# A change to a kernel

A Trainium2 kernel in raw Bass. Each change is traced through the code before it is run; then its result is given, and at the end why.

## The inputs

The reference program's inputs, by name, type and shape:

~~~text
dense_ctx: float32 [512, 16]
ids: int32 [512, 39]
tbl_0: float32 [125000, 16]
tbl_1: float32 [1000, 16]
tbl_2: float32 [1250, 16]
tbl_3: float32 [12500, 16]
tbl_4: float32 [1250, 16]
tbl_5: float32 [1000, 16]
tbl_6: float32 [125000, 16]
tbl_7: float32 [1250, 16]
tbl_8: float32 [1000, 16]
tbl_9: float32 [1000, 16]
tbl_10: float32 [1000, 16]
tbl_11: float32 [12500, 16]
tbl_12: float32 [125000, 16]
tbl_13: float32 [12500, 16]
tbl_14: float32 [1250, 16]
tbl_15: float32 [125000, 16]
tbl_16: float32 [12500, 16]
tbl_17: float32 [1250, 16]
tbl_18: float32 [1250, 16]
tbl_19: float32 [125000, 16]
tbl_20: float32 [1250, 16]
tbl_21: float32 [1250, 16]
tbl_22: float32 [12500, 16]
tbl_23: float32 [1000, 16]
tbl_24: float32 [12500, 16]
tbl_25: float32 [125000, 16]
tbl_26: float32 [1250, 16]
tbl_27: float32 [125000, 16]
tbl_28: float32 [12500, 16]
tbl_29: float32 [125000, 16]
tbl_30: float32 [125000, 16]
tbl_31: float32 [1250, 16]
tbl_32: float32 [1000, 16]
tbl_33: float32 [125000, 16]
tbl_34: float32 [1000, 16]
tbl_35: float32 [125000, 16]
tbl_36: float32 [12500, 16]
tbl_37: float32 [1250, 16]
tbl_38: float32 [12500, 16]
W_top1: float32 [272, 512]
b_top1: float32 [512]
W_top2: float32 [512, 256]
b_top2: float32 [256]
W_top3: float32 [256, 1]
L0_rec_W0: float32 [1521, 128]
L0_rec_W1: float32 [4992, 128]
~~~

## The kernel

This version passes the check below. Parts that the changes do not touch are left out, as marked.

~~~python
from contextlib import ExitStack
import concourse.bass as bass
import concourse.mybir as mybir
import numpy as np
F = 39
D = 16
B = 512
O = 128
P = 128
TILES = B // P
PARTS = 3
R = PARTS * F
PAIRS = F * (F + 1) // 2
PT = -(-PAIRS // P)
REST = PAIRS - (PT - 1) * P
REST_AT = (0, F, 2 * F)
REST_LO = 64
REST_ROWS = 96
ROWS = [P] * (PT - 1) + [REST_ROWS]
assert REST <= F and REST_AT[1] >= 32 and REST_AT[1] + REST <= REST_LO <= REST_AT[2] and REST_AT[2] + REST <= REST_ROWS
CH = 512
CB = CH // D
CPT = P // CB
CHUNKS = TILES * CPT
SUBS = CH // P
SB = P // D
GW = F + 1
STEPS = CHUNKS * PT
SPT = CPT * PT
LAG = 5
B_RING = 2
DIRECT = [[1, 4], [2, 5], [], []]
WHOLE = 2
Z_LAG = 2
Z_RING = Z_LAG + 2
LEAD = 1
RING = LAG + 2
LOOK_P = 125
LOOK_MAX = 1250
LOOKS = [19, 19, 6, 6]
LOOK_SPLIT = 9
IDS_GROUP = 4
CUTS = [[19, 34], [27, 34], [24, 32], [22, 30]]
MATCH_RING = 4
EARLY = 4
NEXT_AT = [0, 17, 47]
NEXT_STEPS = [20, 32, 29]
W1_PIECES = 3
W0_AT = 2
COPY_XI = PT - 1 + LAG
TURN_XI = COPY_XI + 2
REST_XI = TURN_XI + 1
G_AT = [TURN_XI + 4 + 2 * r for r in range(CH // P)]
TURN_A = 1
REST_XT = TURN_A + 1
FILL_A = 4
LAST = STEPS - PT + G_AT[-1] + 1
EMBED_AT = [3, SPT + 2]
SPLIT_AT = [9, 16, 23]
X_AT = [25, 26]
A_AT = 27
S2_AT = SPT - PT + G_AT[-1] + 1
S2_STEPS = [SPT - 2] * (TILES - 2) + [12]
MLP_AT = S2_AT + SPT * (TILES - 2) + 16
HID1, HID2, DC = 512, 256, 16
H1T, H2T = HID1 // P, HID2 // P
CTX_CHUNK = 6
CTX_AT = 9 * PT
CTX_ROWS = 96
XJ = 2
def direct(s):
    return s % PT in DIRECT[s // (CPT * PT)]
SPLITS = [sum(not direct(q) for q in range(s)) for s in range(STEPS)]
DIRECT_STEPS = [s for s in range(STEPS) if direct(s)]
def chunk_at(s, offset):
    i, rest = divmod(s - offset, PT)
    return i if rest == 0 and 0 <= i < CHUNKS else None
def release(bt, number):
    if bt == 0:
        return 0
    if bt == 1:
        return number - EARLY + 1
    return NEXT_AT[bt - 1] + number * NEXT_STEPS[bt - 1] // (F - LOOKS[bt])
def build(nc, ids, row_numbers, small_tables, tables, order, dense_t, w0_pair, w0_mirror, w1,
          wt1, bt1, wt2, bt2, wt3, select, ident16, ident32, out):
    f32, bf16, f32r, i32 = mybir.dt.float32, mybir.dt.bfloat16, mybir.dt.float32r, mybir.dt.int32
    ACT, ALU = mybir.ActivationFunctionType, mybir.AluOpType
# ... lines 88 to 90 left out
    classes = []
# ... lines 92 to 97 left out
    assert LOOKS[0] == LOOKS[1] == small and LOOKS[2] == LOOKS[3] <= classes[0][1]
    look_banks = [(0, LOOK_SPLIT), (LOOK_SPLIT, small)]
    ids_groups = [[(lo, min(lo + IDS_GROUP, n)) for lo in range(0, n, IDS_GROUP)] for n in LOOKS]
    ids_before = [sum(len(g) for g in ids_groups[:bt]) for bt in range(TILES + 1)]
    groups = [list(zip([0] + cuts, cuts + [F])) for cuts in CUTS]
    looks = [(0, *classes[0]), (0, *classes[1]), (2, 0, LOOKS[2])]
    look_class = [0, 1, 0]
    look_blocks = [class_blocks[k] for k in look_class]
    first_match = [sum(look_blocks[:j]) for j in range(len(looks) + 1)]
    split_no = {}
    for bt in range(TILES):
# ... lines 109 to 111 left out
    with ctx:
        def sb(name, shape, dt=f32):
            return ctx.enter_context(nc.sbuf_tensor(name, shape, dt))
        def bank(name):
            return ctx.enter_context(nc.psum_tensor(name, [P, 512], f32))
        def sem(name):
            return ctx.enter_context(nc.semaphore(name))
# ... lines 119 to 124 left out
        xa = sb("xa", [P, 2, P, D])
        sel = sb("sel", [R, PT + 1, P], bf16)
        id16 = sb("id16", [P, P], bf16)
# ... lines 128 to 142 left out
        w1_sb = sb("w1_sb", [O, F, O])
# ... lines 144 to 147 left out
        wt1_sb = sb("wt1_sb", [P, 2, HID1])
        wt1c_sb = sb("wt1c_sb", [CTX_ROWS, HID1], f32r)
        wt2_sb = sb("wt2_sb", [P, H1T, HID2])
# ... lines 151 to 155 left out
        h2 = hidden[:, H1T * B:(H1T + H2T) * B].rearrange("p (k b) -> p k b", b=B)
        y_sb = sb("y_sb", [1, B])
        numbers = sb("numbers", [LOOK_P, sum(class_blocks)])
        g_mem = g[:, :, :, :].rearrange("p s m b -> p (s m b)")
        homes = [[g_mem, 2 * GW * P], [xa[:, :, :, :].rearrange("p k b d -> p (k b d)"), 2 * P * D],
                 [w1_sb[:, :, :].rearrange("p m o -> p (m o)"), F * O], [z[:, :, :].rearrange("p k c -> p (k c)"), Z_RING * CH],
                 [wt1_sb[:, :, :].rearrange("p k h -> p (k h)"), 2 * HID1], [wt2_sb[:, :, :].rearrange("p k h -> p (k h)"), H1T * HID2]]
        def lodge(size):
            home = next(h for h in homes if h[1] >= size)
            mem = home[0][:, 0:size]
            home[0], home[1] = home[0][:, size:], home[1] - size
            return mem
        table, table_top = [], []
        for (lo, hi), c in zip(classes, class_blocks):
            mem = lodge(PARTS * (hi - lo) * c * D)[0:LOOK_P]
            table.append(mem.rearrange("p (k c) -> p k c", k=PARTS))
            table_top.append(mem.bitcast(bf16).rearrange("p (k n c d h) -> p k n c d h", k=PARTS, n=hi - lo, d=D, h=2))
        mem = lodge(2 * TILES * F)
        ids_f = mem.rearrange("p (h c) -> p h c", h=2)
        ids_top = mem.bitcast(bf16).rearrange("p (h t f w) -> p h t f w", h=2, t=TILES, w=2)
        ids16 = []
        for t, lo, hi in looks:
            ids16.append(lodge(2 * (hi - lo) * P // 2)[0:LOOK_P].bitcast(mybir.dt.int16).rearrange(
                "p (t n b) -> p t n b", t=2, b=P))
        one_hot_mem = {k: [lodge((looks[k][2] - looks[k][1]) * P) for c in range(MATCH_RING)] for k in (1, 0)}
        one_hot_mem[2] = one_hot_mem[0]
        one_hot = [[mem[0:LOOK_P, 0:(hi - lo) * P].bitcast(bf16).rearrange("p (t n b) -> p t n b", t=2, b=P)
                    for mem in one_hot_mem[k]] for k, (t, lo, hi) in enumerate(looks)]
        b_bank = [bank(f"b_bank{j}") for j in range(B_RING)]
        l1_bank = [bank(f"l1_bank{j}") for j in range(2)]
        turn_bank = bank("turn_bank")
        xi_bank = bank("xi_bank")
        g_bank = bank("g_bank")
        s2_bank = bank("s2_bank")
        turn_banks = [turn_bank, xi_bank, l1_bank[1]]
        ids_banks = [*l1_bank, turn_bank, xi_bank, g_bank]
        looked_banks = [b_bank, l1_bank, [g_bank], [s2_bank]]
        ids_in = sem("ids_in")
        turner_in = sem("turner_in")
        numbers_in = sem("numbers_in")
        table_in = [sem(f"table_in{k}") for k in range(len(classes))]
# ... lines 197 to 199 left out
        ids_turned = sem("ids_turned")
        ids_taken = sem("ids_taken")
        matched = sem("matched")
        looked_up = sem("looked_up")
        embedded = sem("embedded")
# ... lines 205 to 211 left out
        ctx_rounded = sem("ctx_rounded")
        ctx_split = sem("ctx_split")
        zero_src = sem("zero_src")
        rest1 = sem("rest1")
        rest2 = sem("rest2")
        turn_filled = [sem(f"turn_filled{k}") for k in range(3)]
        turn_taken = [sem(f"turn_taken{k}") for k in range(3)]
# ... lines 219 to 226 left out
        product = sem("product")
# ... lines 228 to 242 left out
        fills = [[("x", 0, 0)], [("x", 0, 1)], [("a", 0, 0)]]
        for s in range(LAST):
            bt, v = divmod(s, SPT)
            if (i := chunk_at(s, TURN_A)) is not None:
                fills[0].append(("xt", i, 0))
            for k, at in enumerate(X_AT):
                if bt + 1 < TILES and v == at:
                    fills[k].append(("x", bt + 1, k))
            if (i := chunk_at(s, TURN_XI)) is not None:
                fills[1].append(("xi", i, 0))
            if (i := chunk_at(s, FILL_A)) is not None and (i + 1) % CPT:
                fills[0].append(("a", i + 1, 0))
            if bt + 1 < TILES and v == A_AT:
                fills[0].append(("a", CPT * (bt + 1), 0))
        fill = {job: (k, n) for k, jobs in enumerate(fills) for n, job in enumerate(jobs)}
        def after(sems, *job):
            k, n = fill[job]
            return sems[k], n + 1
        GATE = [0, 3 * P, B]
        MLP_MM = H1T + H2T + 1
        mlp_bank = [*b_bank, l1_bank[0], s2_bank, *b_bank]
        @block.gpsimd
        def _(pool):
            pool.wait_ge(ids_in, 16)
            for bt in range(TILES):
                for k, (lo, hi) in enumerate(groups[bt]):
                    for n in range(max(lo, LOOKS[bt]), hi):
                        number = n - LOOKS[bt]
                        if bt == 1 and number == 0:
                            pool.wait_ge(looked_up, first_match[2])
                        if (step := release(bt, number)) > 0:
                            pool.wait_ge(product, step)
                        nc.gpsimd.indirect_dma_start(
                            feat[:, bt % 2, 0, n * D:(n + 1) * D], None, tables[order[n]],
                            bass.IndirectOffsetOnAxis(ids_sb[:, bt, order[n]:order[n] + 1], 0)
                        ).then_inc(gathered[bt, k], 16)
        @block.sync
        def _(sp):
            sp.dma_start(ids_sb[:], ids).then_inc(ids_in, 16)
            sp.dma_start(id16[:], ident16).then_inc(turner_in, 16)
            sp.dma_start(numbers[:], row_numbers).then_inc(numbers_in, 16)
            for k in range(len(classes)):
                sp.dma_start(table[k][:, 0, :], small_tables[k]).then_inc(table_in[k], 16)
            sp.dma_start(id32[:], ident32).then_inc(consts_in, 16)
            sp.dma_start(sel[:], select).then_inc(consts_in, 16)
            sp.dma_start(w0p[:], w0_pair.rearrange("t p o -> p t o")).then_inc(w0_in, 16)
            sp.dma_start(w0m[:], w0_mirror.rearrange("t p o -> p t o")).then_inc(w0_in, 16)
            sp.wait_ge(zeroed, 4)
            sp.wait_ge(ones_set, 2)
            for i in range(CHUNKS):
                sp.wait_ge(*after(turn_taken, "xt", i, 0))
                if i >= 2:
                    sp.wait_ge(g_summed, SUBS * (i - 1))
                for b in range(SB):
                    sp.dma_start(diag[b * D:(b + 1) * D, i % 2, :, :, b, :].bitcast(f32),
                                 xt[b * D:(b + 1) * D, i % 2, :, :, :].bitcast(f32)).then_inc(diag_in[i % 2], 16)
                if i == CTX_CHUNK:
                    sp.wait_ge(ctx_zeroed, 1)
                    for lo in range(0, CTX_ROWS, 32):
                        sp.dma_start(ctx_whole[lo:lo + DC, 0, :], dense_t).then_inc(ctx_in, 16)
                        sp.dma_start(ctx_whole[lo:lo + DC, 1, :], wt1[2 * P:2 * P + DC, :]).then_inc(ctx_in, 16)
                if i < W1_PIECES:
                    if i == 0:
                        sp.wait_ge(looked_up, first_match[-1])
                    m = slice(i * F // W1_PIECES, (i + 1) * F // W1_PIECES)
                    sp.dma_start(w1_sb[:, m, :], w1.rearrange("(m n) o -> n m o", n=O)[:, m, :]).then_inc(w1_in, 16)
                if i == W1_PIECES:
                    sp.dma_start(wt1_sb[:], wt1[0:2 * P, :].rearrange("(k p) h -> p k h", p=P)).then_inc(mlp_in, 16)
                    sp.dma_start(wt2_sb[:], wt2.rearrange("(k p) h -> p k h", p=P)).then_inc(mlp_in, 16)
                    sp.dma_start(wt3_sb[:], wt3).then_inc(mlp_in, 16)
                    sp.dma_start(bt1_sb[:], bt1).then_inc(mlp_in, 16)
                    sp.dma_start(bt2_sb[:], bt2).then_inc(mlp_in, 16)
            sp.wait_ge(y_copied, 2)
            sp.dma_start(out.rearrange("b o -> o b"), y_sb[:]).then_inc(y_out, 16)
            sp.wait_ge(y_out, 16)
        @block.scalar
        def _(act):
            def take_x(bt, k, first=0, signal=None):
                end = CB if signal else P
                act.wait_ge(*after(turn_filled, "x", bt, k))
                nc.scalar.activation(
                    xs[:, bt % 2, first:end, k * D // XJ:(k + 1) * D // XJ],
                    turn_banks[k][0:R, :].bitcast(bf16).rearrange("p (d b) -> p b d", b=P)[:, first:end, :],
                    ACT.Copy).then_inc(signal or turn_taken[k], 1)
            def take_a(i):
                bt, c = divmod(i, CPT)
                act.wait_ge(*after(turn_filled, "a", i, 0))
                k = fill["a", i, 0][0]
                nc.scalar.activation(xa[:, bt % 2, c * CB:(c + 1) * CB, :],
                                     turn_banks[k][:].rearrange("p (b d) -> p b d", d=D),
                                     ACT.Copy).then_inc(turn_taken[k], 1)
            def take_xt(i):
                act.wait_ge(*after(turn_filled, "xt", i, 0))
                if i >= 2:
                    act.wait_ge(diag_in[i % 2], 16 * SB * (i // 2))
                nc.scalar.activation(xt[:, i % 2, 0, :, 0:F],
                                     turn_bank[:, 0:SUBS * GW].rearrange("p (s m) -> p s m", m=GW)[:, :, 0:F],
                                     ACT.Copy).then_inc(xt_hi_done, 1)
            def take_ids(t):
                for j, (lo, hi) in enumerate(ids_groups[t]):
                    act.wait_ge(ids_turned, ids_before[t] + j + 1)
                    k = next(k for k, look in enumerate(looks) if look[0] <= t < look[0] + 2 and look[1] <= lo < look[2])
                    nc.scalar.activation(ids16[k][:, t - looks[k][0], lo - looks[k][1]:hi - looks[k][1], :],
                                         ids_banks[j][0:LOOK_P, 0:(hi - lo) * P].rearrange("p (n b) -> p n b", b=P),
                                         ACT.Copy).then_inc(ids_taken, 1)
            act.wait_ge(ids_in, 16)
            nc.scalar.activation(ids_f[:, 0, :], ids_sb[:, :, :].rearrange("p t f -> p (t f)"),
                                 ACT.Copy).then_inc(ids_cast, 1)
            for t in range(TILES):
                take_ids(t)
            act.wait_ge(zero_src, 1)
            for i in range(2):
                for h in range(2):
                    nc.scalar.activation(diag[:, i, h, :, :, :].rearrange("p s b m -> p s (b m)"),
                                         z1[:, 0:SB * GW].unsqueeze(1).broadcast_to([P, SUBS, SB * GW]),
                                         ACT.Copy).then_inc(zeroed, 1)
            act.wait_ge(w0_summed, 1)
            nc.scalar.activation(w0_hi[:], w0p[:], ACT.Copy).then_inc(w0_rounded, 1)
            take_x(0, 0, signal=chunk0_taken)
            take_a(0)
# ... lines 363 to 391 left out
            def relu(m, k):
                lo, hi = GATE[m:m + 2]
                if m == 0 and k == 0:
                    act.wait_ge(mlp_in, 16 * 5)
                    act.wait_ge(s2_done, TILES - 1)
                act.wait_ge(mlp_mm, MLP_MM * m + k + 1)
                h, bias, j = (h1, bt1_sb, k) if k < H1T else (h2, bt2_sb, k - H1T)
                nc.scalar.activation(h[:, j, lo:hi], mlp_bank[k][:, 0:hi - lo], ACT.Relu,
                                     bias=bias[:, j:j + 1]).then_inc(mlp_act, 1)
            for s in range(LAST):
                bt, v = divmod(s, SPT)
                if s == CTX_AT:
                    act.wait_ge(ctx_in, 16 * 6)
                    nc.scalar.activation(dt_sb[:], ctx_whole[:, 0, :], ACT.Copy).then_inc(ctx_rounded, 1)
                    nc.scalar.activation(wt1c_sb[:], ctx_whole[:, 1, :], ACT.Copy).then_inc(ctx_rounded, 1)
                if s < STEPS:
                    round_z(s)
# ... lines 409 to 417 left out
                if (i := chunk_at(s, FILL_A)) is not None and (i + 1) % CPT:
                    take_a(i + 1)
                if bt + 1 < TILES:
                    for k, at in enumerate(X_AT):
                        if v == at:
                            take_x(bt + 1, k)
                    if v == A_AT:
                        take_a(CPT * (bt + 1))
                if s >= MLP_AT and (s - MLP_AT) % 2 == 0 and (s - MLP_AT) // 2 < H1T + H2T:
                    relu(0, (s - MLP_AT) // 2)
# ... lines 428 to 430 left out
        def _(dve):
            def rest_hi(bt, k):
                lo, hi = groups[bt][k]
                cols = slice(lo * D, hi * D)
                if lo < LOOKS[bt]:
                    dve.wait_ge(embedded, 2 * min(bt + 1, 2) + max(bt - 1, 0))
                if hi > LOOKS[bt]:
                    dve.wait_ge(gathered[bt, k], 16 * (hi - max(lo, LOOKS[bt])))
                if bt >= 2:
                    dve.wait_ge(*after(turn_filled, "x", bt - 2, XJ - 1))
                if bt == TILES - 1 and k == 0:
                    dve.wait_ge(ctx_split, 2)
                top = feat_top[:, bt % 2, 0, lo:hi, :, 1].rearrange("p m d -> p (m d)")
                nc.vector.tensor_sub(feat[:, bt % 2, 1, cols], feat[:, bt % 2, 0, cols], top).then_inc(rest1, 1)
            def rest_mid(bt, k):
                lo, hi = groups[bt][k]
                cols = slice(lo * D, hi * D)
                dve.wait_ge(rest1, split_no[bt, k] + 1)
                top = feat_top[:, bt % 2, 1, lo:hi, :, 1].rearrange("p m d -> p (m d)")
                nc.vector.tensor_sub(feat[:, bt % 2, 2, cols], feat[:, bt % 2, 1, cols], top).then_inc(rest2, 1)
            nc.vector.memset(z1[:, 0:SB * GW], 0.0).then_inc(zero_src, 1)
            nc.vector.memset(xt[:, :, 0, :, F:GW].bitcast(f32), 1.0).then_inc(ones_set, 1)
            nc.vector.memset(xt[:, :, 1, :, F:GW].bitcast(f32), 0.0).then_inc(ones_set, 1)
            def match(k):
                t, lo, hi = looks[k]
                need = ids_before[t + 1] + next(j for j, g in enumerate(ids_groups[t + 1]) if g[1] >= hi) + 1
                first_number = sum(class_blocks[:look_class[k]])
                for c in range(look_blocks[k]):
                    if c == 0:
                        dve.wait_ge(ids_taken, need)
                    if k == 2 and c == 0:
                        dve.wait_ge(looked_up, first_match[1])
                    if c >= MATCH_RING:
                        dve.wait_ge(looked_up, first_match[k] + c - MATCH_RING + 1)
                    nc.vector.tensor_scalar(one_hot[k][c % MATCH_RING].rearrange("p t n b -> p (t n b)"),
                                            ids16[k].rearrange("p t n b -> p (t n b)"),
                                            numbers[:, first_number + c:first_number + c + 1], None,
                                            ALU.is_equal).then_inc(matched, 1)
            def split_table(k):
                dve.wait_ge(table_in[k], 16)
                for part in range(PARTS - 1):
                    if part:
                        dve.wait_ge(table_rest, 2 * k + 1)
                    top = table_top[k][:, part, :, :, :, 1].rearrange("p n c d -> p (n c d)")
                    nc.vector.tensor_sub(table[k][:, part + 1, :], table[k][:, part, :], top).then_inc(table_rest, 1)
            def embed(t):
                if t < 2:
                    dve.wait_ge(looked_up, first_match[2])
                    banks = look_banks
                else:
                    dve.wait_ge(looked_up, first_match[3])
                    banks = [(0, LOOKS[t])]
                    dve.wait_ge(*after(turn_filled, "x", t - 2, XJ - 1))
                for bank, (lo, hi) in enumerate(banks):
                    nc.vector.reduce_sum(
                        feat[:, t % 2, 0, lo * D:hi * D].rearrange("p (n d) -> p n d", d=D),
                        looked_banks[t][bank][:, 0:(hi - lo) * PARTS * D].rearrange("p (n k d) -> p n d k", k=PARTS, d=D),
                        mybir.AxisListType.X).then_inc(embedded, 1)
            dve.wait_ge(ids_cast, 1)
            nc.vector.tensor_sub(ids_f[:, 1, :], ids_f[:, 0, :],
                                 ids_top[:, 0, :, :, 1].rearrange("p t f -> p (t f)")).then_inc(ids_rest, 1)
            split_table(0)
            dve.wait_ge(numbers_in, 16)
            match(0)
            split_table(1)
            match(1)
            dve.wait_ge(w0_in, 32)
            nc.vector.tensor_add(w0p[:], w0p[:], w0m[:]).then_inc(w0_summed, 1)
            match(2)
            embed(0)
            embed(1)
            for k in range(len(groups[0])):
                rest_hi(0, k)
                rest_mid(0, k)
            def take_x(first, end, signal):
                dve.wait_ge(*after(turn_filled, "x", 0, 1))
                nc.vector.tensor_copy(
                    xs[:, 0, first:end, D // XJ:D],
                    turn_banks[1][0:R, :].bitcast(bf16).rearrange("p (d b) -> p b d", b=P)[:, first:end, :]
                ).then_inc(signal, 1)
            take_x(0, CB, chunk0_taken)
            def split_w0():
                dve.wait_ge(w0_rounded, 1)
                nc.vector.tensor_sub(w0_lo[:], w0p[:], w0_hi[:].bitcast(f32)).then_inc(w0_summed, 1)
                dve.wait_ge(w0_summed, 2)
                for lo in range(0, REST_ROWS, 32):
                    w = w0_lo if lo == 32 else w0_hi
                    nc.vector.tensor_copy(w0_rest[lo:lo + 32, :], w[lo:lo + 32, PT - 1, :]).then_inc(w0_split, 1)
            def multiply(s):
                i, t = divmod(s, PT)
# ... lines 521 to 557 left out
            def rest_xt(i):
                dve.wait_ge(xt_hi_done, i + 1)
                if i >= 2:
                    dve.wait_ge(diag_in[i % 2], 16 * SB * (i // 2))
                nc.vector.tensor_sub(xt[:, i % 2, 1, :, 0:F],
                                     turn_bank[:, 0:SUBS * GW].rearrange("p (s m) -> p s m", m=GW)[:, :, 0:F],
                                     xt[:, i % 2, 0, :, 0:F].bitcast(f32)).then_inc(turn_taken[0], 1)
# ... lines 565 to 570 left out
            for s in range(LAST):
# ... lines 572 to 576 left out
                if s == CTX_CHUNK * PT:
                    nc.vector.memset(ctx_whole, 0.0).then_inc(ctx_zeroed, 1)
                if s == CTX_AT + 1:
                    dve.wait_ge(ctx_rounded, 2)
# ... lines 581 to 589 left out
                if (i := chunk_at(s, REST_XT)) is not None:
                    rest_xt(i)
                if bt + 1 < TILES:
                    for k, at in enumerate(SPLIT_AT):
                        if v == at:
                            rest_hi(bt + 1, k)
                        if v == at + 1:
                            rest_mid(bt + 1, k)
                for t, at in zip((2, 3), EMBED_AT):
                    if s == at:
                        embed(t)
                tile, k = divmod(s - S2_AT, SPT)
# ... lines 602 to 604 left out
            for m in range(2):
                lo, hi = GATE[m:m + 2]
                dve.wait_ge(mlp_mm, MLP_MM * (m + 1))
                nc.vector.tensor_copy(y_sb[:, lo:hi], l1_bank[1][0:1, lo:hi]).then_inc(y_copied, 1)
        @block.tensor
        def _(pe):
            def turn_ids(t):
                for j, (lo, hi) in enumerate(ids_groups[t]):
                    if t:
                        pe.wait_ge(ids_taken, ids_before[t - 1] + j + 1)
                    for n in range(lo, hi):
                        for h in range(2):
                            last = nc.tensor.matmul(ids_banks[j][0:LOOK_P, (n - lo) * P:(n - lo + 1) * P],
                                                    ids_top[:, h, t, order[n]:order[n] + 1, 1].broadcast_to([P, LOOK_P]),
                                                    id16[:], start=h == 0, stop=h == 1)
                    last.then_inc(ids_turned, 1)
            def look_up(k):
                t0, lo, hi = looks[k]
                for c in range(look_blocks[k]):
                    pe.wait_ge(matched, first_match[k] + c + 1)
                    for t in range(t0, t0 + 2):
                        banks = look_banks if t < 2 else [(0, LOOKS[t])]
                        for n in range(lo, hi):
                            bank = next(j for j, b in enumerate(banks) if b[0] <= n < b[1])
                            at = (n - banks[bank][0]) * PARTS * D
                            last = nc.tensor.matmul(looked_banks[t][bank][:, at:at + PARTS * D],
                                                    one_hot[k][c % MATCH_RING][:, t - t0, n - lo, :],
                                                    table_top[look_class[k]][:, :, n - lo, c, :, 1],
                                                    start=(t, bank) not in opened,
                                                    stop=c == look_blocks[k] - 1 and n == banks[bank][1] - 1)
                            opened.add((t, bank))
                    last.then_inc(looked_up, 1)
            def turn_free(*job):
                k, n = fill[job]
                if n:
                    pe.wait_ge(turn_taken[k], n)
            def turn_x(bt, k):
                turn_free("x", bt, k)
                if k == 0:
                    pe.wait_ge(rest2, split_no[bt, len(groups[bt]) - 1] + 1)
                bank16 = turn_banks[k][:, :].bitcast(bf16)
                for j in range(D // XJ):
                    last = nc.tensor.transpose(bank16[0:R, j * P:(j + 1) * P],
                                               feat_top[:, bt % 2, :, :, k * D // XJ + j, 1].rearrange("p k m -> p (k m)"),
                                               id16[:])
                last.then_inc(turn_filled[fill["x", bt, k][0]], 1)
# ... lines 651 to 657 left out
            def columns(bt, c):
                return xs[:, bt % 2, c * CB:(c + 1) * CB, :].rearrange("p b d -> p (b d)")
            def fill_a(i):
                turn_free("a", i, 0)
                features_there(i)
                k = fill["a", i, 0][0]
                nc.tensor.matmul(turn_banks[k][:], sel[:, PT, :], columns(i // CPT, i % CPT),
                                 start=True, stop=True).then_inc(turn_filled[k], 1)
            def turn_a(i):
                bt, c = divmod(i, CPT)
                turn_free("xt", i, 0)
                for r in range(SUBS):
                    b0 = c * CB + r * SB
                    last = nc.tensor.transpose(turn_bank[:, r * GW:(r + 1) * GW],
                                               xa[0:GW, bt % 2, b0:b0 + SB, :].rearrange("p b d -> p (b d)"),
                                               id32[0:GW, 0:GW])
                last.then_inc(turn_filled[fill["xt", i, 0][0]], 1)
            def select(s):
                i, t = divmod(s, PT)
                bt, c = divmod(i, CPT)
                if s >= B_RING:
                    pe.wait_ge(product, s - B_RING + 1)
                if t == 0:
                    features_there(i)
                nc.tensor.matmul(b_bank[s % B_RING][0:ROWS[t], :], sel[:, t, 0:ROWS[t]], columns(bt, c),
                                 start=True, stop=True).then_inc(selected, 1)
            def layer1(s):
                i, t = divmod(s, PT)
                bank, slot = l1_bank[i % 2], s % RING
                if s == 0:
                    pe.wait_ge(w0_split, 3)
                if direct(s):
                    pe.wait_ge(product, s + 1)
                else:
                    pe.wait_ge(remainder, SPLITS[s] + 1)
                if t == 0 and i >= 2:
                    pe.wait_ge(xi_copied, i - 1)
                if direct(s):
                    nc.tensor.matmul(bank[:], w0p[:, t, :], whole[(s - SPLITS[s]) % WHOLE][:],
                                     start=t == 0, stop=False).then_inc(l1_used, 1)
                elif t == PT - 1:
                    nc.tensor.matmul(bank[:], w0_rest[:], z_hi[0:REST_ROWS, slot, :],
                                     start=False, stop=True).then_inc(l1_used, 1)
                else:
                    nc.tensor.matmul(bank[:], w0_hi[:, t, :], z_hi[:, slot, :], start=t == 0, stop=False)
                    nc.tensor.matmul(bank[:], w0_hi[:, t, :], z_lo[:, slot, :], start=False, stop=False)
                    nc.tensor.matmul(bank[:], w0_lo[:, t, :], z_hi[:, slot, :],
                                     start=False, stop=False).then_inc(l1_used, 1)
            def turn_xi(i):
                pe.wait_ge(xi_copied, i + 1)
                turn_free("xi", i, 0)
                for r in range(SUBS):
                    last = nc.tensor.transpose(xi_bank[:, r * P:(r + 1) * P], xi[:, r * P:(r + 1) * P], id32[:])
                last.then_inc(turn_filled[fill["xi", i, 0][0]], 1)
# ... lines 712 to 754 left out
            def mlp2(m, k):
                lo, hi = GATE[m:m + 2]
                for kk in range(H1T):
                    if k == 0:
                        pe.wait_ge(mlp_act, (H1T + H2T) * m + kk + 1)
                    last = nc.tensor.matmul(mlp_bank[H1T + k][:, 0:hi - lo], wt2_sb[:, kk, k * P:(k + 1) * P],
                                            h1[:, kk, lo:hi], start=kk == 0, stop=kk == H1T - 1)
                last.then_inc(mlp_mm, 1)
            def mlp3(m):
                lo, hi = GATE[m:m + 2]
                if m:
                    pe.wait_ge(y_copied, 1)
                for k in range(H2T):
                    pe.wait_ge(mlp_act, (H1T + H2T) * m + H1T + k + 1)
                    last = nc.tensor.matmul(l1_bank[1][0:1, lo:hi], wt3_sb[:, k:k + 1], h2[:, k, lo:hi],
                                            start=k == 0, stop=k == H2T - 1)
                last.then_inc(mlp_mm, 1)
            opened = set()
            pe.wait_ge(turner_in, 16)
            pe.wait_ge(ids_rest, 1)
            for t in range(TILES):
                turn_ids(t)
            pe.wait_ge(table_rest, 2)
            pe.wait_ge(ids_taken, ids_before[TILES])
            look_up(0)
            pe.wait_ge(table_rest, 4)
            look_up(1)
            look_up(2)
            pe.wait_ge(consts_in, 32)
            for k in range(XJ):
                turn_x(0, k)
            fill_a(0)
            for s in range(LEAD):
                select(s)
            for s in range(LAST):
                bt, v = divmod(s, SPT)
                if s + LEAD < STEPS:
                    select(s + LEAD)
                if (i := chunk_at(s, TURN_A)) is not None:
                    turn_a(i)
                for k, at in enumerate(X_AT):
                    if bt + 1 < TILES and v == at:
                        turn_x(bt + 1, k)
                if (i := chunk_at(s, TURN_XI)) is not None:
                    turn_xi(i)
                for r, at in enumerate(G_AT):
# ... lines 801 to 806 left out
                    fill_a(i + 1)
                if LAG <= s < STEPS + LAG:
                    layer1(s - LAG)
                if bt + 1 < TILES and v == A_AT:
                    fill_a(CPT * (bt + 1))
                if s >= MLP_AT and (s - MLP_AT) % 2 == 0 and (s - MLP_AT) // 2 < H1T + H2T:
                    k = (s - MLP_AT) // 2
                    if k == 0:
                        pe.wait_ge(mlp_in, 16 * 5)
                        pe.wait_ge(z_copied, 2 * (TILES - 1))
                    if k < H1T:
                        mlp1(0, k)
# ... lines 819 to 821 left out
            layer2(TILES - 1, 0, F)
            pe.wait_ge(z_copied, 2 * TILES - 1)
            for k in range(3):
                mlp1(1, k, second=False)
# ... lines 826 to 859 left out
        for at in REST_AT:
# ... lines 861 to 871 left out
def kernel(**inputs):
# ... lines 873 to 877 left out
    order = sorted(range(F), key=lambda f: rows[f])
# ... lines 879 to 911 left out
    aps = {k: nc.dram_tensor(k, v.shape, mybir.dt.from_np(v.dtype), kind="ExternalInput").ap()
           for k, v in arrays.items()}
    tables = [aps.pop(f"tbl_{f}") for f in range(F)]
    small_tables = [aps.pop(f"small_{k}") for k in range(len(blocks))]
    out = nc.dram_tensor("y", (B, 1), mybir.dt.float32, kind="ExternalOutput").ap()
# ... lines 917 to 919 left out
~~~

## The check

Each version is built for the chip and then run in the instruction-level simulator with its race detector on. The run must end, and the outputs must be finite and agree with the reference within bounds. A version can fail by a data race, a semaphore race, a deadlock, NaN or inf, wrong values, a read of memory that it has not written, or a refusal by the build. The simulator fills memory that was never written with NaN and refuses most reads of bytes that still belong to an earlier tile. The race detector takes semaphore waits and drains, with what follows from them, as order. Queue order serves between TensorE's matmuls and transposes, except in the row-tile case below; on another engine it does not order a compute instruction's write after an earlier compute instruction's read, whatever the distance. It also counts as data races, when nothing orders them, two engines on one PSUM bank and 32-partition quadrant, reads included; two matmuls from different row tiles of one tiling mode into one bank and quadrant; and two Pool instructions in which different Q7 cores both read or both write the same 16 partitions, the cores being counted from each operand's start partition. A wait on an engine's compute instruction covers its earlier compute instructions. Most reads of SBUF or PSUM bytes last written under another tensor's name are refused, padding included.

## Change 1, to the kernel above

~~~diff
--- before.py
+++ after.py
@@ -37,14 +37,14 @@
 RING = LAG + 2
 LOOK_P = 125
 LOOK_MAX = 1250
-LOOKS = [19, 19, 6, 6]
+LOOKS = [19, 19, 8, 8]
 LOOK_SPLIT = 9
 IDS_GROUP = 4
-CUTS = [[19, 34], [27, 34], [24, 32], [22, 30]]
-MATCH_RING = 4
-EARLY = 4
-NEXT_AT = [0, 17, 47]
-NEXT_STEPS = [20, 32, 29]
+CUTS = [[19, 34], [26, 33], [22, 31], [22, 31]]
+MATCH_RING = [4, 4, 5]
+MATCH_AT = [0, 1, 2]
+LOOK_AT = [0, 0, 1, 1, 2, 3, 4, 5]
+REST_COLS = 64
 W1_PIECES = 3
 W0_AT = 2
 COPY_XI = PT - 1 + LAG
@@ -55,10 +55,10 @@
 REST_XT = TURN_A + 1
 FILL_A = 4
 LAST = STEPS - PT + G_AT[-1] + 1
-EMBED_AT = [3, SPT + 2]
-SPLIT_AT = [9, 16, 23]
-X_AT = [25, 26]
-A_AT = 27
+EMBED_AT = [8, SPT + 2]
+SPLIT_AT = [[], [8, 14, 19], [8, 14, 19], [9, 16, 21]]
+X_AT = [[], [21, 22], [21, 22], [23, 24]]
+A_AT = [0, 24, 24, 26]
 S2_AT = SPT - PT + G_AT[-1] + 1
 S2_STEPS = [SPT - 2] * (TILES - 2) + [12]
 MLP_AT = S2_AT + SPT * (TILES - 2) + 16
@@ -75,12 +75,6 @@
 def chunk_at(s, offset):
     i, rest = divmod(s - offset, PT)
     return i if rest == 0 and 0 <= i < CHUNKS else None
-def release(bt, number):
-    if bt == 0:
-        return 0
-    if bt == 1:
-        return number - EARLY + 1
-    return NEXT_AT[bt - 1] + number * NEXT_STEPS[bt - 1] // (F - LOOKS[bt])
 def build(nc, ids, row_numbers, small_tables, tables, order, dense_t, w0_pair, w0_mirror, w1,
           wt1, bt1, wt2, bt2, wt3, select, ident16, ident32, out):
     f32, bf16, f32r, i32 = mybir.dt.float32, mybir.dt.bfloat16, mybir.dt.float32r, mybir.dt.int32
@@ -98,7 +92,9 @@
     assert LOOKS[0] == LOOKS[1] == small and LOOKS[2] == LOOKS[3] <= classes[0][1]
     look_banks = [(0, LOOK_SPLIT), (LOOK_SPLIT, small)]
     ids_groups = [[(lo, min(lo + IDS_GROUP, n)) for lo in range(0, n, IDS_GROUP)] for n in LOOKS]
-    ids_before = [sum(len(g) for g in ids_groups[:bt]) for bt in range(TILES + 1)]
+    ids_jobs = [(t, j) for j in range(2) for t in range(2)] + [(t, j) for t in range(2) for j in range(2, len(ids_groups[0]))]
+    ids_jobs += [(t, j) for t in range(2, TILES) for j in range(len(ids_groups[t]))]
+    ids_done = [4, 2 * len(ids_groups[0]), len(ids_jobs)]
     groups = [list(zip([0] + cuts, cuts + [F])) for cuts in CUTS]
     looks = [(0, *classes[0]), (0, *classes[1]), (2, 0, LOOKS[2])]
     look_class = [0, 1, 0]
@@ -156,29 +152,31 @@
         h2 = hidden[:, H1T * B:(H1T + H2T) * B].rearrange("p (k b) -> p k b", b=B)
         y_sb = sb("y_sb", [1, B])
         numbers = sb("numbers", [LOOK_P, sum(class_blocks)])
+        pad = sb("pad", [P, REST_COLS])
         g_mem = g[:, :, :, :].rearrange("p s m b -> p (s m b)")
-        homes = [[g_mem, 2 * GW * P], [xa[:, :, :, :].rearrange("p k b d -> p (k b d)"), 2 * P * D],
-                 [w1_sb[:, :, :].rearrange("p m o -> p (m o)"), F * O], [z[:, :, :].rearrange("p k c -> p (k c)"), Z_RING * CH],
-                 [wt1_sb[:, :, :].rearrange("p k h -> p (k h)"), 2 * HID1], [wt2_sb[:, :, :].rearrange("p k h -> p (k h)"), H1T * HID2]]
-        def lodge(size):
-            home = next(h for h in homes if h[1] >= size)
-            mem = home[0][:, 0:size]
-            home[0], home[1] = home[0][:, size:], home[1] - size
-            return mem
+        homes = {"g": g_mem, "xa": xa[:, :, :, :].rearrange("p k b d -> p (k b d)"),
+                 "w1": w1_sb[:, :, :].rearrange("p m o -> p (m o)"), "z": z[:, :, :].rearrange("p k c -> p (k c)"),
+                 "wt1": wt1_sb[:, :, :].rearrange("p k h -> p (k h)"), "wt2": wt2_sb[:, :, :].rearrange("p k h -> p (k h)")}
+        taken = {}
+        def lodge(home, size):
+            at = taken.get(home, 0)
+            taken[home] = at + size
+            assert at + size <= homes[home].shape[1]
+            return homes[home][:, at:at + size]
         table, table_top = [], []
         for (lo, hi), c in zip(classes, class_blocks):
-            mem = lodge(PARTS * (hi - lo) * c * D)[0:LOOK_P]
+            mem = lodge("g", PARTS * (hi - lo) * c * D)[0:LOOK_P]
             table.append(mem.rearrange("p (k c) -> p k c", k=PARTS))
             table_top.append(mem.bitcast(bf16).rearrange("p (k n c d h) -> p k n c d h", k=PARTS, n=hi - lo, d=D, h=2))
-        mem = lodge(2 * TILES * F)
+        mem = lodge("g", 2 * TILES * F)
         ids_f = mem.rearrange("p (h c) -> p h c", h=2)
         ids_top = mem.bitcast(bf16).rearrange("p (h t f w) -> p h t f w", h=2, t=TILES, w=2)
-        ids16 = []
-        for t, lo, hi in looks:
-            ids16.append(lodge(2 * (hi - lo) * P // 2)[0:LOOK_P].bitcast(mybir.dt.int16).rearrange(
-                "p (t n b) -> p t n b", t=2, b=P))
-        one_hot_mem = {k: [lodge((looks[k][2] - looks[k][1]) * P) for c in range(MATCH_RING)] for k in (1, 0)}
-        one_hot_mem[2] = one_hot_mem[0]
+        ids16 = [lodge(home, (hi - lo) * P)[0:LOOK_P].bitcast(mybir.dt.int16).rearrange("p (t n b) -> p t n b", t=2, b=P)
+                 for home, (t, lo, hi) in zip(("g", "xa", "wt1"), looks)]
+        one_hot_mem = [[lodge(home, (looks[k][2] - looks[k][1]) * P) for home in names]
+                       for k, names in enumerate((("z", "z", "wt2", "xa"), ("w1", "w1", "w1", "xa")))]
+        size = LOOKS[2] * P
+        one_hot_mem.append([homes["w1"][:, c * size:(c + 1) * size] for c in range(4)] + [homes["wt2"][:, 0:size]])
         one_hot = [[mem[0:LOOK_P, 0:(hi - lo) * P].bitcast(bf16).rearrange("p (t n b) -> p t n b", t=2, b=P)
                     for mem in one_hot_mem[k]] for k, (t, lo, hi) in enumerate(looks)]
         b_bank = [bank(f"b_bank{j}") for j in range(B_RING)]
@@ -212,6 +210,7 @@
         ctx_rounded = sem("ctx_rounded")
         ctx_split = sem("ctx_split")
         zero_src = sem("zero_src")
+        rested = sem("rested")
         rest1 = sem("rest1")
         rest2 = sem("rest2")
         turn_filled = [sem(f"turn_filled{k}") for k in range(3)]
@@ -245,14 +244,15 @@
             bt, v = divmod(s, SPT)
             if (i := chunk_at(s, TURN_A)) is not None:
                 fills[0].append(("xt", i, 0))
-            for k, at in enumerate(X_AT):
-                if bt + 1 < TILES and v == at:
-                    fills[k].append(("x", bt + 1, k))
+            if bt + 1 < TILES:
+                for k, at in enumerate(X_AT[bt + 1]):
+                    if v == at:
+                        fills[k].append(("x", bt + 1, k))
             if (i := chunk_at(s, TURN_XI)) is not None:
                 fills[1].append(("xi", i, 0))
             if (i := chunk_at(s, FILL_A)) is not None and (i + 1) % CPT:
                 fills[0].append(("a", i + 1, 0))
-            if bt + 1 < TILES and v == A_AT:
+            if bt + 1 < TILES and v == A_AT[bt + 1]:
                 fills[0].append(("a", CPT * (bt + 1), 0))
         fill = {job: (k, n) for k, jobs in enumerate(fills) for n, job in enumerate(jobs)}
         def after(sems, *job):
@@ -264,24 +264,27 @@
         @block.gpsimd
         def _(pool):
             pool.wait_ge(ids_in, 16)
+            sent = 0
             for bt in range(TILES):
+                if bt >= 2:
+                    pool.wait_ge(*after(turn_filled, "x", bt - 2, XJ - 1))
                 for k, (lo, hi) in enumerate(groups[bt]):
                     for n in range(max(lo, LOOKS[bt]), hi):
-                        number = n - LOOKS[bt]
-                        if bt == 1 and number == 0:
-                            pool.wait_ge(looked_up, first_match[2])
-                        if (step := release(bt, number)) > 0:
-                            pool.wait_ge(product, step)
+                        if sent:
+                            nc.gpsimd.memset(pad[:], 0.0).then_inc(rested, 1)
+                            pool.wait_ge(rested, sent)
                         nc.gpsimd.indirect_dma_start(
                             feat[:, bt % 2, 0, n * D:(n + 1) * D], None, tables[order[n]],
                             bass.IndirectOffsetOnAxis(ids_sb[:, bt, order[n]:order[n] + 1], 0)
                         ).then_inc(gathered[bt, k], 16)
+                        sent += 1
         @block.sync
         def _(sp):
             sp.dma_start(ids_sb[:], ids).then_inc(ids_in, 16)
             sp.dma_start(id16[:], ident16).then_inc(turner_in, 16)
+            sp.dma_start(table[0][:, 0, :], small_tables[0]).then_inc(table_in[0], 16)
             sp.dma_start(numbers[:], row_numbers).then_inc(numbers_in, 16)
-            for k in range(len(classes)):
+            for k in range(1, len(classes)):
                 sp.dma_start(table[k][:, 0, :], small_tables[k]).then_inc(table_in[k], 16)
             sp.dma_start(id32[:], ident32).then_inc(consts_in, 16)
             sp.dma_start(sel[:], select).then_inc(consts_in, 16)
@@ -338,18 +341,20 @@
                 nc.scalar.activation(xt[:, i % 2, 0, :, 0:F],
                                      turn_bank[:, 0:SUBS * GW].rearrange("p (s m) -> p s m", m=GW)[:, :, 0:F],
                                      ACT.Copy).then_inc(xt_hi_done, 1)
-            def take_ids(t):
-                for j, (lo, hi) in enumerate(ids_groups[t]):
-                    act.wait_ge(ids_turned, ids_before[t] + j + 1)
-                    k = next(k for k, look in enumerate(looks) if look[0] <= t < look[0] + 2 and look[1] <= lo < look[2])
-                    nc.scalar.activation(ids16[k][:, t - looks[k][0], lo - looks[k][1]:hi - looks[k][1], :],
-                                         ids_banks[j][0:LOOK_P, 0:(hi - lo) * P].rearrange("p (n b) -> p n b", b=P),
-                                         ACT.Copy).then_inc(ids_taken, 1)
+            def take_ids(job):
+                t, j = ids_jobs[job]
+                lo, hi = ids_groups[t][j]
+                act.wait_ge(ids_turned, job + 1)
+                k = next(k for k, look in enumerate(looks) if look[0] <= t < look[0] + 2 and look[1] <= lo < look[2])
+                nc.scalar.activation(ids16[k][:, t - looks[k][0], lo - looks[k][1]:hi - looks[k][1], :],
+                                     ids_banks[job % len(ids_banks)][0:LOOK_P, 0:(hi - lo) * P].rearrange(
+                                         "p (n b) -> p n b", b=P),
+                                     ACT.Copy).then_inc(ids_taken, 1)
             act.wait_ge(ids_in, 16)
             nc.scalar.activation(ids_f[:, 0, :], ids_sb[:, :, :].rearrange("p t f -> p (t f)"),
                                  ACT.Copy).then_inc(ids_cast, 1)
-            for t in range(TILES):
-                take_ids(t)
+            for job in range(len(ids_jobs)):
+                take_ids(job)
             act.wait_ge(zero_src, 1)
             for i in range(2):
                 for h in range(2):
@@ -418,10 +423,10 @@
                 if (i := chunk_at(s, FILL_A)) is not None and (i + 1) % CPT:
                     take_a(i + 1)
                 if bt + 1 < TILES:
-                    for k, at in enumerate(X_AT):
+                    for k, at in enumerate(X_AT[bt + 1]):
                         if v == at:
                             take_x(bt + 1, k)
-                    if v == A_AT:
+                    if v == A_AT[bt + 1]:
                         take_a(CPT * (bt + 1))
                 if s >= MLP_AT and (s - MLP_AT) % 2 == 0 and (s - MLP_AT) // 2 < H1T + H2T:
                     relu(0, (s - MLP_AT) // 2)
@@ -433,7 +438,7 @@
                 lo, hi = groups[bt][k]
                 cols = slice(lo * D, hi * D)
                 if lo < LOOKS[bt]:
-                    dve.wait_ge(embedded, 2 * min(bt + 1, 2) + max(bt - 1, 0))
+                    dve.wait_ge(embedded, (2, 4, 5, 6)[bt])
                 if hi > LOOKS[bt]:
                     dve.wait_ge(gathered[bt, k], 16 * (hi - max(lo, LOOKS[bt])))
                 if bt >= 2:
@@ -451,18 +456,17 @@
             nc.vector.memset(z1[:, 0:SB * GW], 0.0).then_inc(zero_src, 1)
             nc.vector.memset(xt[:, :, 0, :, F:GW].bitcast(f32), 1.0).then_inc(ones_set, 1)
             nc.vector.memset(xt[:, :, 1, :, F:GW].bitcast(f32), 0.0).then_inc(ones_set, 1)
-            def match(k):
+            def match(k, first, end):
                 t, lo, hi = looks[k]
-                need = ids_before[t + 1] + next(j for j, g in enumerate(ids_groups[t + 1]) if g[1] >= hi) + 1
                 first_number = sum(class_blocks[:look_class[k]])
-                for c in range(look_blocks[k]):
+                for c in range(first, end):
                     if c == 0:
-                        dve.wait_ge(ids_taken, need)
+                        dve.wait_ge(ids_taken, ids_done[k])
                     if k == 2 and c == 0:
-                        dve.wait_ge(looked_up, first_match[1])
-                    if c >= MATCH_RING:
-                        dve.wait_ge(looked_up, first_match[k] + c - MATCH_RING + 1)
-                    nc.vector.tensor_scalar(one_hot[k][c % MATCH_RING].rearrange("p t n b -> p (t n b)"),
+                        dve.wait_ge(looked_up, first_match[2])
+                    if c >= MATCH_RING[k]:
+                        dve.wait_ge(looked_up, first_match[k] + c - MATCH_RING[k] + 1)
+                    nc.vector.tensor_scalar(one_hot[k][c % MATCH_RING[k]].rearrange("p t n b -> p (t n b)"),
                                             ids16[k].rearrange("p t n b -> p (t n b)"),
                                             numbers[:, first_number + c:first_number + c + 1], None,
                                             ALU.is_equal).then_inc(matched, 1)
@@ -489,19 +493,20 @@
             dve.wait_ge(ids_cast, 1)
             nc.vector.tensor_sub(ids_f[:, 1, :], ids_f[:, 0, :],
                                  ids_top[:, 0, :, :, 1].rearrange("p t f -> p (t f)")).then_inc(ids_rest, 1)
+            dve.wait_ge(numbers_in, 16)
+            match(0, 0, MATCH_RING[0])
             split_table(0)
-            dve.wait_ge(numbers_in, 16)
-            match(0)
+            match(0, MATCH_RING[0], look_blocks[0])
             split_table(1)
-            match(1)
+            match(1, 0, look_blocks[1])
             dve.wait_ge(w0_in, 32)
             nc.vector.tensor_add(w0p[:], w0p[:], w0m[:]).then_inc(w0_summed, 1)
-            match(2)
             embed(0)
-            embed(1)
             for k in range(len(groups[0])):
                 rest_hi(0, k)
                 rest_mid(0, k)
+            embed(1)
+            match(2, 0, MATCH_RING[2])
             def take_x(first, end, signal):
                 dve.wait_ge(*after(turn_filled, "x", 0, 1))
                 nc.vector.tensor_copy(
@@ -590,11 +595,14 @@
                 if (i := chunk_at(s, REST_XT)) is not None:
                     rest_xt(i)
                 if bt + 1 < TILES:
-                    for k, at in enumerate(SPLIT_AT):
+                    for k, at in enumerate(SPLIT_AT[bt + 1]):
                         if v == at:
                             rest_hi(bt + 1, k)
                         if v == at + 1:
                             rest_mid(bt + 1, k)
+                for c, at in enumerate(MATCH_AT):
+                    if s == at:
+                        match(2, MATCH_RING[2] + c, MATCH_RING[2] + c + 1)
                 for t, at in zip((2, 3), EMBED_AT):
                     if s == at:
                         embed(t)
@@ -608,19 +616,20 @@
                 nc.vector.tensor_copy(y_sb[:, lo:hi], l1_bank[1][0:1, lo:hi]).then_inc(y_copied, 1)
         @block.tensor
         def _(pe):
-            def turn_ids(t):
-                for j, (lo, hi) in enumerate(ids_groups[t]):
-                    if t:
-                        pe.wait_ge(ids_taken, ids_before[t - 1] + j + 1)
-                    for n in range(lo, hi):
-                        for h in range(2):
-                            last = nc.tensor.matmul(ids_banks[j][0:LOOK_P, (n - lo) * P:(n - lo + 1) * P],
-                                                    ids_top[:, h, t, order[n]:order[n] + 1, 1].broadcast_to([P, LOOK_P]),
-                                                    id16[:], start=h == 0, stop=h == 1)
-                    last.then_inc(ids_turned, 1)
-            def look_up(k):
+            def turn_ids(job):
+                t, j = ids_jobs[job]
+                lo, hi = ids_groups[t][j]
+                if job >= len(ids_banks):
+                    pe.wait_ge(ids_taken, job - len(ids_banks) + 1)
+                for n in range(lo, hi):
+                    for h in range(2):
+                        last = nc.tensor.matmul(ids_banks[job % len(ids_banks)][0:LOOK_P, (n - lo) * P:(n - lo + 1) * P],
+                                                ids_top[:, h, t, order[n]:order[n] + 1, 1].broadcast_to([P, LOOK_P]),
+                                                id16[:], start=h == 0, stop=h == 1)
+                last.then_inc(ids_turned, 1)
+            def look_up(k, first, end):
                 t0, lo, hi = looks[k]
-                for c in range(look_blocks[k]):
+                for c in range(first, end):
                     pe.wait_ge(matched, first_match[k] + c + 1)
                     for t in range(t0, t0 + 2):
                         banks = look_banks if t < 2 else [(0, LOOKS[t])]
@@ -628,7 +637,7 @@
                             bank = next(j for j, b in enumerate(banks) if b[0] <= n < b[1])
                             at = (n - banks[bank][0]) * PARTS * D
                             last = nc.tensor.matmul(looked_banks[t][bank][:, at:at + PARTS * D],
-                                                    one_hot[k][c % MATCH_RING][:, t - t0, n - lo, :],
+                                                    one_hot[k][c % MATCH_RING[k]][:, t - t0, n - lo, :],
                                                     table_top[look_class[k]][:, :, n - lo, c, :, 1],
                                                     start=(t, bank) not in opened,
                                                     stop=c == look_blocks[k] - 1 and n == banks[bank][1] - 1)
@@ -772,17 +781,19 @@
             opened = set()
             pe.wait_ge(turner_in, 16)
             pe.wait_ge(ids_rest, 1)
-            for t in range(TILES):
-                turn_ids(t)
+            for job in range(ids_done[1]):
+                turn_ids(job)
             pe.wait_ge(table_rest, 2)
-            pe.wait_ge(ids_taken, ids_before[TILES])
-            look_up(0)
+            look_up(0, 0, look_blocks[0])
+            for job in range(ids_done[1], len(ids_jobs)):
+                turn_ids(job)
             pe.wait_ge(table_rest, 4)
-            look_up(1)
-            look_up(2)
+            pe.wait_ge(ids_taken, len(ids_jobs))
+            look_up(1, 0, look_blocks[1])
             pe.wait_ge(consts_in, 32)
             for k in range(XJ):
                 turn_x(0, k)
+            pe.wait_ge(embedded, 4)
             fill_a(0)
             for s in range(LEAD):
                 select(s)
@@ -790,11 +801,15 @@
                 bt, v = divmod(s, SPT)
                 if s + LEAD < STEPS:
                     select(s + LEAD)
+                for c, at in enumerate(LOOK_AT):
+                    if s == at:
+                        look_up(2, c, c + 1)
                 if (i := chunk_at(s, TURN_A)) is not None:
                     turn_a(i)
-                for k, at in enumerate(X_AT):
-                    if bt + 1 < TILES and v == at:
-                        turn_x(bt + 1, k)
+                if bt + 1 < TILES:
+                    for k, at in enumerate(X_AT[bt + 1]):
+                        if v == at:
+                            turn_x(bt + 1, k)
                 if (i := chunk_at(s, TURN_XI)) is not None:
                     turn_xi(i)
                 for r, at in enumerate(G_AT):
@@ -807,7 +822,7 @@
                     fill_a(i + 1)
                 if LAG <= s < STEPS + LAG:
                     layer1(s - LAG)
-                if bt + 1 < TILES and v == A_AT:
+                if bt + 1 < TILES and v == A_AT[bt + 1]:
                     fill_a(CPT * (bt + 1))
                 if s >= MLP_AT and (s - MLP_AT) % 2 == 0 and (s - MLP_AT) // 2 < H1T + H2T:
                     k = (s - MLP_AT) // 2
~~~

### Trace

1. Hunks in order.
 - Constants: `LOOKS` becomes [19, 19, 8, 8]. `CUTS`, `EMBED_AT`, `SPLIT_AT`, `X_AT` and `A_AT` move. `MATCH_RING` becomes per look [4, 4, 5]. `MATCH_AT`, `LOOK_AT` and `REST_COLS` are new.
 - `release` is removed; `ids_before` gives way to `ids_jobs`/`ids_done`.
 - `pad` and `rested` are new. `lodge` takes a named home (g, xa, w1, z, wt1, wt2).
 - `fills` uses per-tile times.
 - Pool: `release` waits are replaced by a memset of `pad`, `rested` waits and a `turn_filled` wait for bt >= 2.
 - Sync: `table[0]` loads earlier.
 - ACT: `take_ids` runs per job, on `ids_banks[job % 5]`.
 - DVE: `match` is ranged and reordered; `embed(1)` follows the tile 0 splits.
 - PE: `turn_ids` runs per job, jobs 10 to 13 follow `look_up(0)`, the `ids_taken` wait moves, an `embedded` 4 wait is added, and `look_up(2)` moves into the step loop.

2. Constants by hand. PT = 7, CPT = 4, SPT = 28, STEPS = 112. `LOOKS` of 19 gives 5 id groups and 8 gives 2. `ids_jobs` is (0,0),(1,0),(0,1),(1,1), then (0,2..4),(1,2..4), then (2,0),(2,1),(3,0),(3,1): 14 jobs, with `ids_done` = [4, 10, 14]. The class lines are left out; the three `MATCH_AT` plus ring 5, and eight `LOOK_AT` entries, fit eight blocks for class 0, whose end must be at least 8 by the assert. With that end at 8, ids groups 0 and 1 cover class 0, as `ids_done[0]` = 4 needs.

3. Do the lodgings fit? z holds 4*512 = 2048 columns and two slots of 8*128 = 1024 fill it. wt2 holds 4*256 = 1024 and gets one slot. wt1 holds 1024 and gets `ids16[2]`, 1024. w1 holds 4992 and gets 3*1408 = 4224, later 4*1024. xa holds 4096 and gets 1408 + 1024 + 1408 = 3840. These are exact or smaller, and the new assert guards `lodge`.

4. Pool. Each gather but the first is preceded by a memset of `pad`, then `pool.wait_ge(rested, sent)`: sent = 1 waits for one increment, sent = 2 for two. Repeated memsets use the same partitions and are separated by the wait. For bt = 2 the reuse of feat slot 0 is gated by `turn_filled` of x(0, 1). PE reached that after `rest2`, so the DVE reads of the slot are covered too. `pad` is never read. It closes.

5. ACT reading ids against PE. `ids_banks = [*l1_bank, turn_bank, xi_bank, g_bank]` is untouched, and so is `looked_banks = [b_bank, l1_bank, [g_bank], [s2_bank]]`. Job 5 is (0,3) and goes to `ids_banks[0]`, which is `l1_bank[0]`. PE issues it after `ids_taken` >= 1; jobs 6 to 9 wait for 2 to 5. After job 9, PE therefore knows that jobs 0 to 4 were taken, and nothing of job 5.

6. What does PE wait for next? `pe.wait_ge(table_rest, 2)`, then in `look_up(0, ...)` `pe.wait_ge(matched, first_match[0] + c + 1)`. The old line `pe.wait_ge(ids_taken, ids_before[TILES])` stood before `look_up(0)`; it now stands, as `len(ids_jobs)`, before `look_up(1)`.

7. Could DVE carry the missing order? `match(0, 0, 4)` waits `ids_taken` >= `ids_done[0]` = 4. `split_table(0)` waits `table_in[0]` and its own `table_rest`. Blocks c >= 4 wait `looked_up` only. The first DVE wait above 4 is `ids_done[1]` = 10 in `match(1, ...)`, after all of `match(0)`. So neither `matched` nor `table_rest` carries job 5's completion.

8. Which bank does `look_up(0)` write? For t = 1 and n = 0..7, `look_banks` (0, 9) gives bank 0, so `looked_banks[1][0]` is `l1_bank[0]`, with start=True at its first matmul. ACT's `take_ids(5)` reads `l1_bank[0][0:125, 0:512]` and signals `ids_taken` 6, which PE has not waited for. TensorE write against ScalarE read on one bank and all four quadrants is unordered. The Trainium skill's PSUM page states that two engines on one bank and quadrant at once collide, and that hardware neither arbitrates nor stalls. This is a data race.

9. Is there also a numeric fault? After `look_up(0)`, PE runs jobs 10 to 13. Job 10 is (2,0), 10 % 5 = 0, `l1_bank[0]` again, with `start=h == 0` over columns 0 to 511. It waits `ids_taken` >= 6, so ACT is done with job 5. But `l1_bank[0]` holds the finished sums of features 0..7 of tile 1, and `embed(1)` reads them only later. Ids overwrite them, and `look_up(1)` adds feature 8 with start=False because (1, 0) is in `opened`. On a chip, tile 1 features would become wrong. This fault is certain on every schedule.

10. Jobs 11 to 13 use `l1_bank[1]`, `turn_bank` and `xi_bank`. With class 0 ending at 8, bank 1 of tile 1 is not yet opened, and `look_up(1)` starts it afresh after `ids_taken` 14. These do no harm.

11. Deadlock in the spread `look_up(2)`? DVE issues c = 0..4 before its loop, after `looked_up` >= `first_match[2]`. c = 5 at DVE step 0 needs one look, which PE does at s = 0 after `select(1)`, and that has no `product` wait. c = 6 needs two, also at s = 0. c = 7 at step 2 needs three, PE s = 1. PE c = 5, 6, 7 come at s = 3, 4, 5. No cycle shows in the printed lines.

12. Reuse after the looks. `fill_a(0)` writes `l1_bank[1]` and `select(0)` writes `b_bank[0]`; `pe.wait_ge(embedded, 4)` covers both reads by `embed`. The w1 DMA waits `looked_up` `first_match[-1]`, and wt1 and wt2 follow on the same sequencer. `embed(2)` at step 8 precedes the g blocks at s >= 17, through `product` waits in `select`. `_pairs`, `multiply`, `g_block` and others are left out and not needed here.

13. Weighing. Two faults stand: the unordered `l1_bank[0]` access between `take_ids(5)` and `look_up(0)`, and the overwritten sums of tile 1. Both are fixed by the program text. The race lies earlier in the run, and the detector has no wait or drain to accept. The forecast is a data race reported first, with wrong values behind it.

Verdict before the run: it fails with a data race (chance of passing: 3 in 100).

### Result

The version failed with a data race.

~~~text
PsumBankConflict: PSUM bank conflict (core 0): PE WRITE(l1_bank0) and the earlier Activation READ(l1_bank0) both use PSUM bank 2, partitions 0-31, and nothing orders them: the earlier instruction is Activation instruction #7 and engine PE is only synchronized with Activation instructions through #6.
Prior Instruction I-768 : ACT Activation wait:S[ids_turned]>=6 out=[dt.int16@xa_set+512:[[8192, 125], [1, 512]]] in=[dt.float32@l1_bank0_set:[[512, 125], [1, 512]], 0, 1, 0] func=ActivationFunctionType.Copy  update:S[ids_taken]++1
Current Instruction I-2497 :  PE Matmult out=[dt.float32@l1_bank0_set:[[512, 128], [1, 48]]] in=[dt.bfloat16@g_set+1:[[20480, 125], [2048, 3], [2, 16]], dt.bfloat16@z_set+1024:[[4096, 125], [1, 128]]] start_tensor_calc=True stop_tensor_calc=False tile_size=(128, 128) tile_position=(0, 0) 
~~~

## Trying a fix

Step 8 of the trace found it: ACT instruction #7, the prior instruction I-768 waiting `ids_turned` >= 6, is `take_ids(5)`; the current I-2497 is tile 1's first `look_up(0)` matmul into `l1_bank[0]`. PE has waited only through #6, job 4. Step 9's overwrite shares the cure.

~~~diff
--- before.py
+++ after.py
@@ -187,5 +187,5 @@
         s2_bank = bank("s2_bank")
         turn_banks = [turn_bank, xi_bank, l1_bank[1]]
-        ids_banks = [*l1_bank, turn_bank, xi_bank, g_bank]
+        ids_banks = [turn_bank, xi_bank, g_bank, s2_bank]
         looked_banks = [b_bank, l1_bank, [g_bank], [s2_bank]]
         ids_in = sem("ids_in")
~~~

`look_up(0)` writes only `b_bank` and `l1_bank`, now disjoint from the ids banks, so neither the race nor the overwrite by jobs 10 and 11 remains. The ring of four follows `len(ids_banks)`: job 4 waits for one take. `ids_taken` 14 precedes every `turn_x` and `look_up(2)`, which reuse these banks. No bank is added. The remaining risk is a hidden fault in the new lodgings or in left-out lines. Chance of passing: 80 in 100.

The patched version passed the check.

The run confirms that no race, wrong value or deadlock remains in the simulator; the patched version was not run on a chip. The patch cures the fault by separating the banks and keeps every move of the change. Of the two jobs named above, only job 10 overwrote sums: before the patch job 11 wrote `l1_bank[1]`, which holds none until `look_up(1)` (step 10). It gives up one bank of the ids ring, so job 4 now waits for a take. A wait for job 5 before `look_up(0, ...)` would order the reported pair, but would leave job 10's overwrite.

## Why change 1 failed

The rule is the check's: two engines on one PSUM bank and quadrant without order count as a race, reads included. In the passing kernel `pe.wait_ge(ids_taken, ids_before[TILES])` before `look_up(0)` protected these lines.

The Trainium skill's PSUM page says such an overlap raises `PSUM_COLLISION` and colliding reads mostly get wrong data, so a run on a chip would go wrong when the two coincide (none was made).

The trace in hindsight. Step 8 decided it, on the waits counted in steps 5 to 7. The offsets in the message, `xa_set+512` = (12 - 8) * 128 and `z_set+1024` = 8 * 128, settle step 2's assumed class end of 8.

Step 9's second fault was not shown by a run of its own, since the race stopped the check first. The patched version does not have it: 10 % 4 = 2 selects `g_bank`. Step 12's order through `product` rests partly on the left-out `multiply` and `g_block`.

To carry over. When a wait that covered a whole phase is moved past a consumer or split by job, recount how far the remaining waits reach, and compare the PSUM banks and quadrants that other engines may still be accessing, or have yet to read, with those the next matmuls write.
